# Two adaLN transformer layers: attention with a dense FFN, then a MoE

A Trainium2 kernel in raw Bass, and a series of changes to it. Each change is traced through the code, then its result is given.

The kernel keeps the residual stream of eight batches of 256 tokens in the SBUF tensor `residual` and runs two layers over it, each with attention and a feed-forward part. In layer 0 a call of `turn0` can work on several batches at once: attention of `ia`, the FFN of `jf`, the pending FFN residual of the batch before `jf`, and the first rotations of `nxt`. The sync, GpSimd, scalar, vector and tensor engines each have their own instruction stream. Order between engines comes from semaphores only: `wait(eng, sem, b, per, n)` waits for `b * per + n`, where `per` is the number of increments a batch makes. The eight PSUM banks go by several names, so `ring[0]` serves in turn as `B_Q[0]`, `B_QST[1]` and `B_MAX[1]`, and a handover of a bank between engines rests on these counts.

## The inputs

The reference program's inputs, by name, type and shape:

~~~text
L0_attn_x: float32 [8, 256, 256]
L0_attn_Wq: float32 [256, 256]
L0_attn_Wk: float32 [256, 64]
L0_attn_Wv: float32 [256, 64]
L0_attn_Wo: float32 [256, 256]
L0_ffn_W1: float32 [1024, 256]
L0_ffn_W2: float32 [256, 1024]
L0_ffn_W3: float32 [1024, 256]
L0_c: float32 [8, 256]
L0_wmod: float32 [256, 1536]
L1_attn_Wq: float32 [256, 2048]
L1_attn_bq: float32 [2048]
L1_attn_Wk: float32 [256, 128]
L1_attn_bk: float32 [128]
L1_attn_Wv: float32 [256, 128]
L1_attn_bv: float32 [128]
L1_attn_Wo: float32 [2048, 256]
L1_attn_bo: float32 [256]
L1_ffn_gate_w: float32 [16, 256]
L1_ffn_w13: float32 [16, 352, 256]
L1_ffn_w2: float32 [16, 256, 176]
L1_ffn_sw13: float32 [704, 256]
L1_ffn_sw2: float32 [256, 352]
L1_c: float32 [8, 256]
L1_wmod: float32 [256, 1536]
~~~

## The kernel

This version passes the check below. Parts that the changes do not touch are left out, as marked.

~~~python
from contextlib import ExitStack
import concourse.bass as bass
from concourse import mybir
import numpy as np
F32 = mybir.dt.float32
F32R = mybir.dt.float32r
BF16 = mybir.dt.bfloat16
ALU = mybir.AluOpType
ACT = mybir.ActivationFunctionType
AX = mybir.AxisListType
P = 128
NB = 8
T = 256
D = 256
KC = D // P
TT = T // P
KV = 8
REP = 4
DH = 8
HID = 1024
HT = HID // P
EXP = 16
TOPK = 6
INNER = 176
SHARED = 2 * INNER
MOE = EXP * INNER + SHARED
MT = (MOE + P - 1) // P
# ... lines 28 to 30 left out
EPS = 1e-5
MASK = -1e38
EARLY = 8
BF16_ONE = 0x3f80
NC = EXP + 1
C_ID, C_HAD, C_MASK, C_COS, C_SIN = 0, P, 2 * P, 3 * P, 3 * P + T
C_ONES = C_SIN + T
C_ALL = C_ONES + 1
S_Q = C_ALL
S_K = S_Q + REP * 2 * P
S_ALL = S_K + 2 * 2 * P
# ... lines 42 to 76 left out
def spread(ap, axis, n):
    shape = list(ap.shape)
    shape[axis] = n
    return ap.to_broadcast(shape)
def wait(eng, sem, b, per, n):
    v = b * per + n
    if isinstance(v, int) and v <= 0:
        return
    eng.wait_ge(sem, v)
def stand(eng, turns):
    eng.sem_inc(turns, 1)
class Steps:
    def __init__(self, sem, per):
        self.sem, self.per, self.b, self.n = sem, per, 0, 0
    def start(self, b):
        assert self.n in (0, self.per), (self.sem.name if hasattr(self.sem, "name") else "", self.n, self.per)
        self.b, self.n = b, 0
    def __call__(self, eng, ins, hold=True):
        ins.then_inc(self.sem, 1)
        self.n += 1
        if hold:
            eng.wait_ge(self.sem, self.b * self.per + self.n)
def adaln_two_layers(nc, x, consts, selrows, cT, wmod, wq, wk, wv, wo, w13, w2, wk1, wv1, bcol1, wo1, bo1,
                     gate, moe, gate_rows, out):
    ctx = ExitStack()
    with ctx:
        def sb(name, shape, dt=F32):
            return ctx.enter_context(nc.sbuf_tensor(name, shape, dt))
        def sem(name):
            return ctx.enter_context(nc.semaphore(name))
        XA = sb("residual", [P, NB * TT, D])
        IDT = sb("ident", [P, P])
# ... lines 109 to 114 left out
        GW = sb("gate_w", [P, KC, EXP])
        CT = sb("cond_T", [P, 2, KC, NB])
        CS = sb("cond_silu", [P, 2, KC, NB])
        MODC = sb("mod_cols", [P, 2, NB, 8])
        MB_ = [sb("mod_b_attn", [P, 4]), sb("mod_b_ffn", [P, 4])]
        GB_ = [sb("gate_b_attn", [P, D]), sb("gate_b_ffn", [P, D])]
        IDB = sb("ident_bf16", [P, P], BF16)
        HALF = sb("minus_half", [P, TT])
        ST = [sb("bn_attn", [P, TT, 6]), sb("bn_ffn", [P, TT, 6])]
        MV = [sb("mv_attn", [P, TT, 2]), sb("mv_ffn", [P, TT, 2])]
        VE = [sb("ve_attn", [P, TT]), sb("ve_ffn", [P, TT])]
        RS = [sb("rstd_attn", [P, TT]), sb("rstd_ffn", [P, TT])]
        XN = [sb("xn_attn", [P, TT, D]), sb("xn_ffn", [P, TT, D])]
        HTT = [sb("hT_attn", [P, KC, T]), sb("hT_ffn", [P, KC, T])]
        HFH = sb("hT_ffn_high", [P, KC, T], F32R)
        HFL = sb("hT_ffn_low", [P, KC, T], F32R)
        HB = [sb(f"hid{i}", [P, T]) for i in range(3)]
        HH = [sb(f"hid_high{i}", [P, T], F32R) for i in range(3)]
        HL = [sb(f"hid_low{i}", [P, T], F32R) for i in range(3)]
        def slot(j, per):
            def of(j):
                return 1 if j % 3 == 0 and j == per - 1 else j % 3
            before = j - 1
            while of(before % per) != of(j):
                before -= 1
            return of(j), before
        def aliased(name, shape, *names):
            with nc.sbuf_tensor(name, shape, F32) as t:
                return t
        TW = 4 * P + D
        SETUP = aliased("setup_area", [P, EARLY * 2 * TW])
        WHI_A = sb("moe_high_a", [P, EARLY, TW], F32R)
        RAW_A = aliased("moe_raw_a", [P, EARLY, TW])
        WLO_A = sb("moe_low_a", [P, EARLY, TW], F32R)
        WMOD = SETUP[:, 0:6144].rearrange("p (l k n) -> p l k n", l=2, k=KC)
# ... lines 150 to 152 left out
        SELQK = SETUP[:, 10240:10240 + S_ALL - S_Q]
        layer0 = ExitStack()
        def s0(name, shape, dt=F32):
            return layer0.enter_context(nc.sbuf_tensor(name, shape, dt))
        CON = s0("constants", [P, C_ALL])
# ... lines 158 to 161 left out
        SELQ = s0("sel_q", [P, REP, 2, P], F32R)
        SELK = s0("sel_k", [P, 2, 2, P], F32R)
        WQ = s0("wq", [P, KC, 2, D])
        WK = s0("wk", [P, KC, 2, 64])
        WV = s0("wv", [P, KC, 64])
        WO = s0("wo", [P, KC, D])
# ... lines 168 to 172 left out
        RT = s0("rope_tmp", [P, 2, T])
        QR = s0("qk_rot", [P, 3, T])
        QH = s0("qk_high", [P, 3, T], F32R)
        QL = s0("qk_low", [P, 3, T], F32R)
        QST = s0("q_stack", [P, 2, REP, T], F32R)
        KST = s0("k_stack", [P, 2, T], F32R)
        VA = s0("v_aug", [P, TT, KV, 32])
        NM = s0("minus_max", [P, TT, 2, 4, REP])
        NMS = s0("minus_max_split", [P, TT, 2, 2, 4, REP], F32R)
        NMT = s0("minus_max_T", [32, 2, T], F32)
        PR = [s0("probs0", [P, 6 * T]), s0("probs1", [P, 6 * T])]
        MODR = PR[0][0:NB, :]
        GR = PR[1][0:NB, 0:2 * D].rearrange("b (s d) -> b s d", s=2)
        GT = PR[1][0:NB, 2 * D:4 * D].rearrange("b (s d) -> b s d", s=2)
        OS = s0("ctx_raw", [P, KV, T])
        W2F = OS
        RD = s0("recip_den", [P, TT, KV, REP])
        CX = XN[0]
        CXT = XN[1][:, :, :]
        layer0.close()
        LATE = MT - EARLY
        LOTS = [0, 1, 3, 6, 10, 14, LATE]
        WHI_B = sb("moe_high_b", [P, LATE, TW], F32R)
        RAW_B = aliased("moe_raw_b", [P, LATE, TW])
        WLO_B = sb("moe_low_b", [P, LATE, TW], F32R)
        SELC = sb("sel_expert", [3 * NC, MT * P], BF16)
# ... lines 199 to 203 left out
        SM = sb("softmax1", [P, 8])
        NM1, NMB1, DEN1, RDN1 = SM[:, 0:2], SM[:, 2:4], SM[:, 4:6], SM[:, 6:8]
        LMX = sb("r_max", [P, TT])
        SE = sb("r_exp", [P, TT, EXP])
        ZZ = sb("r_sum", [P, TT])
        RZ = sb("r_rsum", [P, TT])
        S18 = sb("r_scores", [P, TT, EXP + 2])
        M8 = sb("r_top8", [P, TT, 8])
        RP = sb("r_replaced", [P, TT, EXP + 2])
        CW = sb("r_combine", [P, TT, NC])
        CW2 = sb("r_rest", [P, TT, NC])
        WS = sb("r_wsum", [P, TT])
        CSP = sb("r_split", [P, TT, 3, NC], BF16)
        CTT = sb("r_split_T", [3 * NC, T], BF16)
        def moe_tile(j, k, h, rows):
            hi, lo, n = (WHI_A, WLO_A, j) if j < EARLY else (WHI_B, WLO_B, j - EARLY)
            at = (2 * h + k) * P
            return hi[:, n, at:at + rows], lo[:, n, at:at + rows]
        def moe_down(j, rows):
            hi, lo, n = (WHI_A, WLO_A, j) if j < EARLY else (WHI_B, WLO_B, j - EARLY)
            return hi[0:rows, n, 4 * P:TW], lo[0:rows, n, 4 * P:TW]
        PS = ctx.enter_context(nc.psum_tensor("psum", [P, 8, 512], F32))
        SPA = PS[:, 0:2, :].rearrange("p b n -> p (b n)")
        SPB = PS[:, 2, :]
        ring = [PS[:, i, :] for i in range(4)]
        OP = PS[:, 4, :]
        GUP = [PS[:, 5, :], PS[:, 6, :]]
        FO = PS[:, 7, :]
        CTX = [OP, ring[3]]
        B_Q, B_K, B_V = (ring[0], OP), GUP[0], ring[3]
        B_KST, B_QST = ring[1], (ring[3], ring[0], ring[3], ring[3])
        B_MAX = (ring[1], ring[0], ring[2], OP)
        B_NMT = ring[3]
        B_OT = (ring[1], ring[2], ring[3], OP)
        B_XNT, B_CTXT, B_WO = ring[0], ring[1], ring[2]
        CB = OP
        GUP1 = [PS[:, 5, :], PS[:, 6, :], PS[:, 3, :]]
        def bank1(j):
            last = MT - 1
            if j == last:
                return GUP1[1], j - 2
            return GUP1[j % 3], (j - 3 if j >= 3 else {0: last - 3, 1: last, 2: last - 1}[j] - MT)
# ... lines 246 to 256 left out
        def names(layer, which):
            return {n: sem(f"{n}_{layer}{which}") for n in (
                "gate_in", "mv", "rstd", "xn", "xnT", "hT", "hT_split", "x_done")}
        L = [dict(attn=names(0, "a"), ffn=names(0, "f")), dict(attn=names(1, "a"), ffn=names(1, "f"))]
        s = {n: sem(n) for n in (
            "q_ps", "k_ps", "v_ps", "rope_done", "qk_rot", "qk_high", "qk_split", "v_done", "kst_ps", "kst_done", "qst_ps",
            "qst_act", "qst_dve", "s_ps", "max_done", "nm_split", "nmT_ps", "nmT_done",
            "st_ps", "exp_done", "masked", "pv_ps", "o_done", "oT_ps", "ctx_done", "ctxT_ps", "ctxT_done",
            "wo_ps", "wo_read",
# ... lines 266 to 275 left out
        def xtile(b, tt):
            if isinstance(b, int):
                return XA[:, b * TT + tt, :]
            return XA[:, bass.ds(b * TT + tt, 1), :].rearrange("p a d -> p (a d)")
        def xboth(b):
            return XA[:, b * TT:(b + 1) * TT, :] if isinstance(b, int) else XA[:, bass.ds(b * TT, TT), :]
# ... lines 282 to 288 left out
        def before(jf):
            return None if jf is None or (isinstance(jf, int) and jf == 0) else jf - 1
# ... lines 291 to 294 left out
        DVE0_CTX = {0: 4, 1: 5, 3: 6}
        ACT0_CTX = {0: ("tanh", 4), 1: ("high", 4), 2: ("tanh", 5), 3: ("high", 5), 4: ("tanh", 6), 5: ("high", 6)}
        POOL0_CTX = {1: 4, 3: 5, 5: 6}
        def layer1_turns(eng, turn):
            turn(0, None, None)
            turn(1, 0, None)
            with eng.Fori(2, NB) as i:
                turn(i, i - 1, i - 2)
            turn(None, NB - 1, NB - 2)
        STEPS_PE = {2: "xnT", 4: "kv", 6: "scores", 10: "probsT", 12: "ctx", 14: "wo", 17: "xnT2", 19: "logits"}
        STEPS_ACT = {3: "modulate", 18: "modulate2", 5: "kv", 7: "v", 8: "exp", 11: "probsT", 13: "ctx", 20: "route"}
        STEPS_DVE = {0: "mean", 1: "norm", 7: "max", 9: "softmax", 15: "wo", 16: "norm2", 20: "max2", 21: "route"}
        STEPS_POOL = {0: "rstd", 15: "rstd2"}
# ... lines 308 to 316 left out
        def _(sp):
# ... lines 318 to 345 left out
            def gate_row(layer, side, b):
                n = L[layer]["attn" if side == 0 else "ffn"]
                wait(sp, n["x_done"], b, 1, 0)
                src = gate_rows[layer, b:b + 1, side, :] if isinstance(b, int) else \
                    gate_rows[layer, bass.ds(b, 1), side, :]
                sp.dma_start(GB_[side][:, :], spread(src, 0, P)).then_inc(n["gate_in"], 16)
            def turn0(ia, jf, nxt):
                if jf is not None:
                    gate_row(0, 1, jf)
                if ia is not None:
                    gate_row(0, 0, ia)
                    for c in range(2):
                        wait(sp, s["nmT_done"], ia, 2, c + 1)
                        for hl in range(2):
                            row = 3 * DH + hl
                            sp.dma_start(
                                QST[row:P:32, c, :, :].rearrange("g r t -> g (r t)").bitcast(F32),
                                NMT[16 * hl:16 * hl + 16, c, :]).then_inc(rows_in[c], 16)
            def turn1(ia, jf, prev):
                if ia is not None:
                    gate_row(1, 0, ia)
                if prev is not None:
                    store(prev)
                if jf is not None:
                    gate_row(1, 1, jf)
            def store(b):
                wait(sp, L[1]["ffn"]["x_done"], b, 1, 1)
                dst = out[b * T:(b + 1) * T, :] if isinstance(b, int) else out[bass.ds(b * T, T), :]
                sp.dma_start(dst.rearrange("(n p) d -> p n d", p=P), xboth(b)).then_inc(out_stored, 16)
            layer0_turns(sp, turn0)
            sp.wait_ge(L[0]["attn"]["x_done"], NB)
            sp.wait_ge(L[0]["ffn"]["x_done"], NB)
            for n, lot in enumerate(ld_late):
                lo, hi = LOTS[n], LOTS[n + 1]
# ... lines 380 to 386 left out
        def _(po):
            n_ = [0]
            def step(ins):
                n_[0] += 1
                ins.then_inc(pool_setup, 1)
                po.wait_ge(pool_setup, n_[0])
# ... lines 393 to 404 left out
            def low_tile(j, b, per, high, low):
                i, _ = slot(j, per)
                wait(po, s[high], b, per, j + 1)
                po.tensor_tensor(HL[i][:, :], HB[i][:, :], HH[i][:, :].bitcast(F32), ALU.subtract)\
                    .then_inc(s[low], 1)
# ... lines 410 to 434 left out
                def tile(j):
                    if jf is not None:
                        low_tile(j, jf, HT, "high0", "low0")
# ... lines 438 to 463 left out
            layer0_turns(po, turn0)
            def turn1(ia, jf, prev):
                for j in range(MT - 1):
                    if jf is not None:
# ... lines 468 to 481 left out
        def _(act):
# ... lines 483 to 487 left out
            def split_hT(layer, b):
                m = L[layer]["ffn"]
                wait(act, m["hT"], b, 1, 1)
                nc.scalar.activation(HFH[:, :, :], HTT[1][:, :, :], ACT.Copy).then_inc(m["hT_split"], 1)
            def tanh0(b, j):
                wait(act, s["gu0_ps"], b, HT, j + 1)
                i, before = slot(j, HT)
                wait(act, s["low0"], b, HT, before + 1)
                nc.scalar.activation(HB[i][:, :], GUP[j % 2][:, 0:T], ACT.Tanh, scale=0.5).then_inc(s["tanh0"], 1)
            def high_tile(j, b, per, hid, used, high):
                wait(act, s[hid], b, per, j + 1)
                i, before = slot(j, per)
                wait(act, s[used], b, per, before + 1)
                nc.scalar.activation(HH[i][:, :], HB[i][:, :], ACT.Copy).then_inc(s[high], 1)
            def modulate(layer, which, b, bank):
                side = 0 if which == "attn" else 1
                m = L[layer][which]
                wait(act, mod_cols_in[layer][side], b, 1, 1)
                wait(act, m["xnT"], b, 1, 1)
                if which == "ffn":
                    wait(act, m["hT_split"], b, 2, 0)
                for k in range(KC):
                    ins = nc.scalar.activation(HTT[side][:, k, :], bank[:, k * T:(k + 1) * T], ACT.Identity,
                                               scale=MB_[side][:, 2 + k:3 + k], bias=MB_[side][:, k:k + 1])
                ins.then_inc(m["hT"], 1)
            def high_qk(b, c):
                rows = P if c < 2 else 64
                wait(act, s["qk_rot"], b, 3, {2: 1, 0: 2, 1: 3}[c])
                nc.scalar.activation(QH[0:rows, c, :], QR[0:rows, c, :], ACT.Copy).then_inc(s["qk_high"], 1)
            def start0(b):
                high_qk(b, 2)
                high_qk(b, 0)
                wait(act, s["v_ps"], b, 1, 1)
                nc.scalar.activation(VA[:, :, :, 0:DH], B_V[:, 0:2 * 64].rearrange("p (t g d) -> p t g d", t=TT, g=KV),
                                     ACT.Copy).then_inc(s["v_done"], 1)
            def turn0(ia, jf, nxt):
                b = ia
                def tanh(j):
                    if jf is not None:
                        tanh0(jf, j)
                def high(j):
                    if jf is not None:
                        high_tile(j, jf, HT, "hid0", "down0_used", "high0")
                def evac_qst(m):
                    wait(act, s["qst_ps"], b, 4, m + 1)
                    half = slice(0, 2) if m % 2 == 0 else slice(2, 4)
                    nc.scalar.activation(QST[:, m // 2, half, :].rearrange("p r t -> p (r t)"), B_QST[m],
                                         ACT.Copy).then_inc(s["qst_act"], 1)
                def evac_nmT(c):
                    wait(act, s["nmT_ps"], b, 2, c + 1)
                    wait(act, rows_in[c], b, 32, 0)
                    nc.scalar.activation(NMT[:, c, :], B_NMT[0:32, 0:T], ACT.Copy).then_inc(s["nmT_done"], 1)
                if ia is not None:
                    wait(act, s["kst_ps"], b, 1, 1)
                    nc.scalar.activation(KST[:, :, :].rearrange("p c t -> p (c t)"), B_KST, ACT.Identity,
                                         bias=ones24).then_inc(s["kst_done"], 1)
                    evac_qst(0)
                    high_qk(b, 1)
                if jf is not None:
                    modulate(0, "ffn", jf, GUP[1])
                    split_hT(0, jf)
                if ia is not None:
                    tanh(0)
                    evac_qst(2)
                    tanh(1)
                    high(0)
                    evac_qst(3)
                    tanh(2)
                    high(1)
                    high(2)
                    evac_nmT(0)
                    tanh(3)
                    high(3)
                    evac_nmT(1)
                    if isinstance(b, int) and b == 0:
                        act.wait_ge(gates_stored, 32)
                        act.wait_ge(consts_ready, 1)
                    for g in range(KV):
                        wait(act, s["pv_ps"], b, KV, g - 1)
                        wait(act, s["st_ps"], b, 2 * KV, 2 * g + 1)
                        nc.scalar.activation(PR[g % 2][:, 0:4 * T], SPA, ACT.Exp, scale=SC0).then_inc(s["exp_done"], 1)
                        wait(act, s["st_ps"], b, 2 * KV, 2 * g + 2)
                        nc.scalar.activation(PR[g % 2][:, 4 * T:6 * T], SPB, ACT.Exp, scale=SC0).then_inc(s["exp_done"], 1)
                        if g in ACT0_CTX:
                            what, j = ACT0_CTX[g]
                            (tanh if what == "tanh" else high)(j)
                    if nxt is not None:
                        modulate(0, "attn", nxt, B_XNT)
                    tanh(7)
                    wait(act, s["ctxT_ps"], b, 1, 1)
                    nc.scalar.activation(CXT.rearrange("p k t -> p (k t)"), B_CTXT, ACT.Copy)\
                        .then_inc(s["ctxT_done"], 1)
                    high(7)
                    if nxt is not None:
                        start0(nxt)
                else:
                    tanh(0)
                    for j in range(1, HT):
                        tanh(j)
                        high(j - 1)
                    high(HT - 1)
            modulate(0, "attn", 0, ring[3])
            act.wait_ge(consts_ready, 1)
            start0(0)
            layer0_turns(act, turn0)
            def tanh1(b, j):
                bank, _ = bank1(j)
                wait(act, s["gu1_ps"], b, MT, j + 1)
                i, before = slot(j, MT)
                wait(act, s["low1"], b, MT, before + 1)
                nc.scalar.activation(HB[i][:, :], bank[:, 0:T], ACT.Tanh, scale=0.5).then_inc(s["tanh1"], 1)
            def chain(what, b):
                if what == "modulate":
                    modulate(1, "attn", b, ring[0])
                if what == "modulate2":
                    modulate(1, "ffn", b, ring[1])
                if what == "kv":
                    wait(act, s["kv1_ps"], b, 1, 1)
# ... lines 606 to 621 left out
                if what == "route":
                    wait(act, s["lmax"], b, 1, 1)
                    for tt in range(TT):
                        nc.scalar.activation(SE[:, tt, :], ring[2][:, tt * EXP:(tt + 1) * EXP], ACT.Exp, bias=LMX[:, tt:tt + 1],
                                             accum_out=ZZ[:, tt:tt + 1]).then_inc(s["lexp"], 1)
            def turn1(ia, jf, prev):
                if jf is not None:
                    wait(act, s["cT_ps"], jf, 1, 1)
                    if prev is not None:
                        wait(act, s["cb_ps"], prev, MT, MT)
                    nc.scalar.activation(CTT[:, :], ring[0].bitcast(BF16)[0:3 * NC, 0:T], ACT.Copy).then_inc(s["cT_done"], 1)
                    tanh1(jf, 0)
# ... lines 634 to 651 left out
        def _(dve):
            n_ = [0]
            def step(ins):
                n_[0] += 1
                ins.then_inc(dve_setup, 1)
                dve.wait_ge(dve_setup, n_[0])
# ... lines 658 to 670 left out
            def mean(layer, which, b):
# ... lines 672 to 677 left out
                if which == "ffn":
                    wait(dve, L[layer]["attn"]["x_done"], b, 1, 1)
                elif layer == 1:
                    wait(dve, L[0]["ffn"]["x_done"], b, 1, 1)
                stand(dve, turns["dve"])
                for tt in range(TT):
# ... lines 684 to 698 left out
            def low_hT(layer, b):
                m = L[layer]["ffn"]
                wait(dve, m["hT_split"], b, 2, 1)
                dve.tensor_tensor(HFL[:, :, :], HTT[1][:, :, :], HFH[:, :, :].bitcast(F32), ALU.subtract)\
                    .then_inc(m["hT_split"], 1)
            def shifts(layer, which, b):
                side = 0 if which == "attn" else 1
                mc = MODC[:, layer, b:b + 1, 4 * side:4 * side + 4] if isinstance(b, int) else \
                    MODC[:, layer, bass.ds(b, 1), 4 * side:4 * side + 4]
                wait(dve, L[layer][which]["hT"], b, 1, 0)
                dve.tensor_copy(MB_[side][:, :], mc.rearrange("p a c -> p (a c)")).then_inc(mod_cols_in[layer][side], 1)
            def residual(layer, which, b, ps, Y, st, filled, per, read, bias=None):
                m = L[layer][which]
                g = spread(GB_[0 if which == "attn" else 1][:, :].rearrange("p (a d) -> p a d", a=1), 1, TT)
                wait(dve, s[filled], b, per, per)
                wait(dve, m["gate_in"], b, 16, 16)
                src = ps.rearrange("p (t d) -> p t d", t=TT)
                if bias is not None:
                    dve.tensor_tensor(Y, src, spread(bias[:, :].rearrange("p (a d) -> p a d", a=1), 1, TT),
                                      ALU.add).then_inc(s[read], 1)
                    wait(dve, s[read], b, 1, 1)
                    st(dve, dve.tensor_tensor(Y, Y, g, ALU.mult))
                else:
                    dve.tensor_tensor(Y, src, g, ALU.mult).then_inc(s[read], 1)
                    wait(dve, s[read], b, 1, 1)
                dve.tensor_tensor(xboth(b), xboth(b), Y, ALU.add).then_inc(m["x_done"], 1)
            dve.wait_ge(ld_x, 16)
            mean(0, "attn", 0)
# ... lines 727 to 746 left out
                step(dve.tensor_scalar(GT[:, :, :], GT[:, :, :], 0.25, None, ALU.max))
                if l == 1:
                    dve.wait_ge(gates_stored, 16)
                step(dve.tensor_scalar(GR[:, :, :], g, 0.0, 2.0, ALU.is_ge, ALU.mult))
                step(dve.tensor_scalar(GR[:, :, :], GR[:, :, :], -1.0, None, ALU.add))
                dve.tensor_tensor(GR[:, :, :], GR[:, :, :], GT[:, :, :], ALU.mult).then_inc(gr_ready, 1)
            dve.wait_ge(w2_ping, 1)
            for h, src, dst in ((1, W2PING, W2RAW), (2, W2RAW, W2PING), (4, W2PING, W2F[:, :, :])):
                v = src.rearrange("p (n s h) d -> p n s (h d)", s=2, h=h)
                o = dst.rearrange("p (n s h) d -> p n s (h d)", s=2, h=h)
                dve.tensor_tensor(o[:, :, 0, :], v[:, :, 0, :], v[:, :, 1, :], ALU.add)
                ins = dve.tensor_tensor(o[:, :, 1, :], v[:, :, 0, :], v[:, :, 1, :], ALU.subtract)
                if h < 4:
                    step(ins)
                else:
                    ins.then_inc(w2_done, 1)
            a0 = Steps(ch["dve_a0"], 2 + 4)
            f0 = Steps(ch["dve_f0"], HT)
            def rotate(b, c):
                rows, n = (P if c < 2 else 64), {2: 1, 0: 2, 1: 3}[c]
                ps = (B_Q[c] if c < 2 else B_K)[0:rows, :]
                if c < 2:
                    wait(dve, s["q_ps"], b, 2, c + 1)
                else:
                    wait(dve, s["k_ps"], b, 1, 1)
                wait(dve, s["qk_rot"], b, 3, n - 1)
                dve.tensor_tensor(RT[0:rows, 0, :], ps[:, 0:T], cosT[0:rows, :], ALU.mult)
                dve.tensor_tensor(RT[0:rows, 1, :], ps[:, T:2 * T], sinT[0:rows, :], ALU.mult).then_inc(s["rope_done"], 1)
                wait(dve, s["rope_done"], b, 3, n)
                dve.tensor_tensor(QR[0:rows, c, :], RT[0:rows, 0, :], RT[0:rows, 1, :], ALU.add).then_inc(s["qk_rot"], 1)
            def low_qk(b, c):
                rows = P if c < 2 else 64
                wait(dve, s["qk_high"], b, 3, {2: 1, 0: 2, 1: 3}[c])
                dve.tensor_tensor(QL[0:rows, c, :], QR[0:rows, c, :], QH[0:rows, c, :].bitcast(F32),
                                  ALU.subtract).then_inc(s["qk_split"], 1)
            def start0(b):
                rotate(b, 2)
                rotate(b, 0)
                low_qk(b, 2)
                low_qk(b, 0)
            def hidden0(b, j):
                wait(dve, s["tanh0"], b, HT, j + 1)
                hid = HB[slot(j, HT)[0]][:, :]
                f0(dve, dve.scalar_tensor_tensor(hid, hid, 1.0, GUP[j % 2][:, 0:T], ALU.add, ALU.mult))
                dve.tensor_tensor(hid, hid, GUP[j % 2][:, T:2 * T], ALU.mult).then_inc(s["hid0"], 1)
            def residual0(b):
                residual(0, "ffn", b, FO, RT[:, :, :], None, "down0_used", HT, "ffn0_read")
            def turn0(ia, jf, nxt):
                b, prev = ia, before(jf)
                def tile(j):
                    if jf is not None:
                        hidden0(jf, j)
                def maxima(g):
                    c, gg = g // 4, g % 4
                    for u in range(3):
                        n = 3 * g + u
                        wait(dve, s["s_ps"], b, 3 * KV, n + 1)
                        to = NM[:, 0, c, gg, :] if u == 0 else NM[:, 1, c, gg, 2 * u - 2:2 * u]
                        dve.tensor_reduce(to, B_MAX[n % 4].rearrange("p (r t) -> p r t", r=REP if u == 0 else 2),
                                          AX.X, ALU.max, negate=True).then_inc(s["max_done"], 1)
                def split_maxima(c):
                    wait(dve, s["max_done"], b, 3 * KV, 12 * c + 12)
                    wait(dve, s["nmT_ps"], b, 2, c)
                    nm = NM[:, :, c, :, :]
                    a0(dve, dve.tensor_copy(NMS[:, :, c, 0, :, :], nm))
                    dve.tensor_tensor(NMS[:, :, c, 1, :, :], nm, NMS[:, :, c, 0, :, :].bitcast(F32), ALU.subtract)\
                        .then_inc(s["nm_split"], 1)
# ... lines 814 to 816 left out
                if ia is not None:
                    a0.start(b)
                    rotate(b, 1)
                    wait(dve, s["qst_ps"], b, 4, 2)
                    dve.tensor_copy(QST[:, 0, 2:4, :].rearrange("p r t -> p (r t)"), B_QST[1]).then_inc(s["qst_dve"], 1)
                    maxima(0)
                    if jf is not None:
                        norm(0, "ffn", jf)
                    low_qk(b, 1)
                    maxima(1)
                    if prev is not None:
                        residual0(prev)
                    if jf is not None:
                        low_hT(0, jf)
# ... lines 831 to 842 left out
                            tile(4)
                        wait(dve, s["pv_ps"], b, KV, g + 1)
                        dve.tensor_copy(OS[:, g, :], CTX[g % 2][:, 0:T]).then_inc(s["o_done"], 1)
                        if g > 0 and g in DVE0_CTX:
                            tile(DVE0_CTX[g])
                        if g == 3 and nxt is not None:
                            if isinstance(nxt, int) and nxt == 1:
                                dve.wait_ge(ld_x, 32)
                            mean(0, "attn", nxt)
                        if g == 5 and nxt is not None:
                            norm(0, "attn", nxt)
                    for n in range(4):
                        tt, q = n // 2, n % 2
                        wait(dve, s["oT_ps"], b, 4, n + 1)
                        v = B_OT[n].rearrange("p (g r e) -> p g r e", g=4, r=REP)
                        rd = RD[:, tt, 4 * q:4 * q + 4, :]
                        a0(dve, dve.reciprocal(rd, v[:, :, :, DH]))
                        for g in range(4):
                            ins = dve.tensor_tensor(
                                CX[:, tt, (4 * q + g) * 32:(4 * q + g + 1) * 32].rearrange("p (r d) -> p r d", r=REP),
                                v[:, g, :, 0:DH],
                                spread(rd[:, g, :].rearrange("p (r o) -> p r o", o=1), 2, DH), ALU.mult)
                        ins.then_inc(s["ctx_done"], 1)
                    tile(7)
                    if nxt is not None:
                        if prev is not None:
                            wait(dve, L[0]["ffn"]["x_done"], prev, 1, 1)
                        start0(nxt)
                    residual(0, "attn", b, B_WO, XN[0][:, :, :], None, "wo_ps", 1, "wo_read")
                else:
                    norm(0, "ffn", jf)
                    residual0(prev)
                    low_hT(0, jf)
                    for j in range(HT):
                        tile(j)
                    residual0(jf)
            start0(0)
            layer0_turns(dve, turn0)
            a1 = Steps(ch["dve_a1"], 3)
            r1 = Steps(ch["dve_r1"], 14)
            step(dve.memset(S18[:, :, :], -1.0))
            step(dve.memset(CW[:, :, :], 0.5))
            def gated1(b, j):
                if j < MT:
                    bank, _ = bank1(j)
                    wait(dve, s["tanh1"], b, MT, j + 1)
                    hid = HB[slot(j, MT)[0]][:, :]
                    dve.scalar_tensor_tensor(hid, hid, 1.0, bank[:, 0:T], ALU.add, ALU.mult)\
                        .then_inc(s["act1"], 1)
                if j > 0:
                    wait(dve, s["gated1"], b, MT, j)
                    wait(dve, s["cb_ps"], b, MT, j)
# ... lines 895 to 901 left out
            def max2(b):
                wait(dve, s["lg_ps"], b, 1, 1)
                dve.tensor_reduce(LMX[:, :], ring[2][:, 0:TT * EXP].rearrange("p (t e) -> p t e", t=TT), AX.X, ALU.max,
                                  negate=True).then_inc(s["lmax"], 1)
# ... lines 906 to 934 left out
            def chain(what, b):
# ... lines 936 to 957 left out
                if what == "route":
                    route(b, r1)
            def turn1(ia, jf, prev):
                if jf is not None:
                    gated1(jf, 0)
                if prev is not None:
                    residual(1, "ffn", prev, FO, XN[1][:, :, :], None, "down1_used", MT, "ffn1_read")
                for j in range(MT - 1):
                    if jf is not None:
# ... lines 967 to 976 left out
        def _(pe):
# ... lines 978 to 1028 left out
            def gu0(b, j):
# ... lines 1030 to 1035 left out
                for h in range(2):
                    ins = product3(GUP[j % 2][:, h * T:(h + 1) * T],
                                   [((W13H[:, k, h, j * P:(j + 1) * P], W13L[:, k, h, j * P:(j + 1) * P]),
                                     (HFH[:, k, :], HFL[:, k, :])) for k in range(KC)], low)
# ... lines 1040 to 1050 left out
            def proj_q(b, c):
                for h in range(2):
                    for k in range(KC):
                        ins = mm(B_Q[c][:, h * T:(h + 1) * T], WQ[:, k, h, c * P:(c + 1) * P], HTT[0][:, k, :],
                                 start=(k == 0), stop=(k == KC - 1))
                ins.then_inc(s["q_ps"], 1)
# ... lines 1057 to 1063 left out
            def proj_v(b):
                for tt in range(TT):
                    for k in range(KC):
                        ins = mm(B_V[:, tt * 64:(tt + 1) * 64], HTT[0][:, k, tt * P:(tt + 1) * P], WV[:, k, :],
                                 start=(k == 0), stop=(k == KC - 1))
                ins.then_inc(s["v_ps"], 1)
            def turn0(ia, jf, nxt):
                b, prev = ia, before(jf)
                def down0(f, j):
                    down(f, j, "low0", "down0_used", "ffn0_read", HT, (W2HI[:, j, :], W2LO[:, j, :]))
                def parts(n):
                    if jf is not None:
                        for what, j in PE0.get(n, ()):
                            (gu0 if what == "gu" else down0)(jf, j)
# ... lines 1078 to 1080 left out
                if ia is not None:
                    proj_q(b, 1)
                    wait(pe, s["qk_split"], b, 3, 1)
                    for c in range(2):
                        for hl, src in enumerate((QH, QL)):
                            ins = mm(B_KST[:, c * T:(c + 1) * T], SELK[0:64, c, hl, :], src[0:64, 2, :],
                                     start=(hl == 0), stop=(hl == 1))
                    ins.then_inc(s["kst_ps"], 1)
                    def q_stack(m):
                        wait(pe, s["qk_split"], b, 3, 2 if m < 2 else 3)
                        if m == 0:
                            wait(pe, s["v_done"], b, 1, 1)
                        if m > 1:
                            wait(pe, s["qst_act"], b, 3, m - 1)
                        for r2 in range(2):
                            for hl, src in enumerate((QH, QL)):
                                ins = mm(B_QST[m][:, r2 * T:(r2 + 1) * T], SELQ[:, 2 * (m % 2) + r2, hl, :],
                                         src[:, m // 2, :], start=(hl == 0), stop=(hl == 1))
                        ins.then_inc(s["qst_ps"], 1)
                    q_stack(0)
                    q_stack(1)
                    mk = mask_b[:, :].rearrange("p (a s) -> p a s", a=1)
                    def scores(g):
                        c, R = g // 4, slice(32 * (g % 4), 32 * (g % 4) + 3 * DH)
                        if g == 0:
                            wait(pe, s["qst_act"], b, 3, 1)
                            wait(pe, s["qst_dve"], b, 1, 1)
                        if g == 4:
                            wait(pe, s["qst_act"], b, 3, 3)
                        for u in range(3):
                            n = 3 * g + u
                            if n == 0:
                                wait(pe, s["kst_done"], b, 1, 1)
                            elif n == 2:
                                wait(pe, s["wo_read"], b, 1, 0)
                            elif n == 3:
                                wait(pe, s["rope_done"], b, 3, 3)
                            elif n > 3:
                                wait(pe, s["max_done"], b, 3 * KV, n - 3)
                            bank = B_MAX[n % 4]
                            if u == 0:
                                mm(bank.rearrange("p (r t) -> p r t", r=REP), IDB[:, :], spread(mk, 1, REP), start=True,
                                   stop=False, skip_group_check=True)
                                for r in range(REP):
                                    ins = mm(bank[:, r * P:(r + 1) * P], QST[R, c, r, 0:P], KST[R, c, 0:P], start=False,
                                             stop=True, skip_group_check=True)
                            else:
                                mm(bank.rearrange("p (r t) -> p r t", r=2)[:, :, P:T], IDB[:, :], spread(mk, 1, 2),
                                   start=True, stop=False, skip_group_check=True)
                                for r in range(2):
                                    ins = mm(bank[:, r * T:(r + 1) * T], QST[R, c, 2 * u - 2 + r, P:T], KST[R, c, :],
                                             start=False, stop=True, skip_group_check=True)
                            ins.then_inc(s["s_ps"], 1)
                    def maxT(c):
                        wait(pe, s["nm_split"], b, 2, c + 1)
                        if c == 0:
                            wait(pe, s["qst_act"], b, 3, 3)
                        else:
                            wait(pe, s["nmT_done"], b, 2, 1)
                        stand(pe, turns["pe"])
                        for tt in range(TT):
                            ins = nc.tensor.transpose(B_NMT[0:32, tt * P:(tt + 1) * P],
                                                      NMS[:, tt, c, :, :, :].rearrange("p h g r -> p (h g r)").bitcast(F32), ident)
                        ins.then_inc(s["nmT_ps"], 1)
                    scores(0)
                    if prev is not None:
                        down0(prev, HT - 2)
                        down0(prev, HT - 1)
                    if jf is not None:
                        wait(pe, s["hid0"], jf, HT, 0)
                        xnT(0, "ffn", jf, GUP[1])
                    for g in range(1, KV):
                        scores(g)
# ... lines 1154 to 1222 left out
                else:
                    down0(prev, HT - 2)
                    down0(prev, HT - 1)
                    wait(pe, s["hid0"], jf, HT, 0)
                    xnT(0, "ffn", jf, GUP[1])
                    gu0(jf, 0)
                    for j in range(HT):
# ... lines 1230 to 1238 left out
            def gu1(b, j):
# ... lines 1240 to 1245 left out
                if isinstance(b, int) and b == 0:
                    if j >= EARLY:
                        pe.wait_ge(late_done, j - EARLY + 1)
                    elif j == 0:
                        pe.wait_ge(early_done, 2 * EARLY)
                for h in range(2):
# ... lines 1252 to 1254 left out
            def cb(b, j):
                wait(pe, s["hid1"], b, MT, j)
                mm(CB[:, 0:T], SELC[:, j * P:(j + 1) * P], CTT[:, :], start=True, stop=True).then_inc(s["cb_ps"], 1)
            def down1(b, j):
                down(b, j, "low1", "down1_used", "ffn1_read", MT, moe_down(j, P))
            def chain(what, b):
                H = HTT[0]
# ... lines 1262 to 1300 left out
                if what == "logits":
# ... lines 1302 to 1306 left out
                    ins.then_inc(s["lg_ps"], 1)
            def turn1(ia, jf, prev):
                if jf is not None:
                    gu1(jf, 0)
                if prev is not None:
                    down1(prev, MT - 2)
                    down1(prev, MT - 1)
                if jf is not None:
                    wait(pe, s["csplit"], jf, 1, 1)
# ... lines 1316 to 1339 left out
def kernel(**inputs):
# ... lines 1341 to 1344 left out
    def swapped(w):
        w = w.reshape(D, -1, 2, DH // 2)
        return w[:, :, ::-1, :].reshape(D, -1)
    def half(which):
        rows = a["L1_ffn_w13"][:, which * INNER:(which + 1) * INNER, :].reshape(EXP * INNER, D)
        return np.concatenate([rows, a["L1_ffn_sw13"][which * SHARED:(which + 1) * SHARED]])
    def rows(*parts):
        w = np.stack(parts)
        return w.reshape(len(parts), -1, P, w.shape[-1]).transpose(2, 1, 0, 3)
    def one(w):
        return rows(w)[:, :, 0, :]
    def tiles(w):
        return np.concatenate([w, np.zeros((MT * P - MOE, D), w.dtype)]).reshape(MT, P, D)
    def halves(which):
        return tiles(half(which)).transpose(0, 2, 1).reshape(MT, KC, P, P).transpose(2, 0, 1, 3)
# ... lines 1360 to 1382 left out
    args = [nc.dram_tensor(k, v.shape, mybir.dt.from_np(v.dtype), kind="ExternalInput").ap() for k, v in arrays.items()]
    gate_rows = nc.dram_tensor("gate_rows", (2, NB, 2, D), F32, kind="Internal").ap()
    out = nc.dram_tensor("out_x", (NB * T, D), F32, kind="ExternalOutput").ap()
# ... lines 1386 to 1389 left out
~~~

## The check

Each version is built for the chip and then run in the instruction-level simulator with its race detector on. The run must end, and the outputs must be finite and agree with the reference within bounds. A version can fail by a data race (a PSUM bank conflict among them), a semaphore race, a deadlock, NaN or inf, wrong values, a read of memory that it has not written, or a refusal by the build. The simulator fills memory that was never written with NaN and refuses most reads of bytes that still belong to an earlier tile.

## Change 1, to the kernel above

~~~diff
--- before.py
+++ after.py
@@ -865,8 +865,6 @@
                         ins.then_inc(s["ctx_done"], 1)
                     tile(7)
                     if nxt is not None:
-                        if prev is not None:
-                            wait(dve, L[0]["ffn"]["x_done"], prev, 1, 1)
                         start0(nxt)
                     residual(0, "attn", b, B_WO, XN[0][:, :, :], None, "wo_ps", 1, "wo_read")
                 else:
~~~

The change removes the wait on `x_done` of the layer 0 ffn that the vector engine made for `prev` before calling `start0(nxt)` in `turn0`. Two things are to be checked: whether the last read of `RT` in `residual0(prev)` is ordered before `rotate(nxt, 2)` writes `RT`, and whether every reader of the residual rows of `prev` in `XA` still follows their update.

In `residual0(prev)` the buffer `Y` is `RT[:, :, :]`, and its last reader is the add into `xboth(b)` that carries `x_done`. It is issued after `maxima(1)`, in the same turn as `start0(nxt)`. Between them the loop over `n` runs `a0(dve, dve.reciprocal(rd, v[:, :, :, DH]))` four times. `Steps` holds by default and `a0` counts 2 + 4 per batch, so the fourth call parks the vector engine until the count is 6b + 6, which only the fourth reciprocal completes. The Trainium skill, page "PSUM — Partial Sum Buffer", states that VectorE's queue is strict FIFO and that engine-attached updates fire on completion. The add stands in front of that reciprocal, so its reads of `RT` are over before `rotate(nxt, 2)` issues.

`start0` touches `RT`, `QR`, `QH`, `QL` and PSUM banks, and never `XA`. The updated rows of `prev` are taken up by layer 1 through `mean`, whose branch `elif layer == 1:` keeps `wait(dve, L[0]["ffn"]["x_done"], b, 1, 1)`. Those readers still follow the update.

Verdict: it passes the check.

Result: the version passed the check.

## Change 2, on top of change 1

~~~diff
--- before.py
+++ after.py
@@ -1102,18 +1102,19 @@
                         c, R = g // 4, slice(32 * (g % 4), 32 * (g % 4) + 3 * DH)
                         if g == 0:
                             wait(pe, s["qst_act"], b, 3, 1)
-                            wait(pe, s["qst_dve"], b, 1, 1)
                         if g == 4:
                             wait(pe, s["qst_act"], b, 3, 3)
                         for u in range(3):
                             n = 3 * g + u
                             if n == 0:
                                 wait(pe, s["kst_done"], b, 1, 1)
+                            elif n == 1:
+                                wait(pe, s["qst_dve"], b, 1, 1)
                             elif n == 2:
                                 wait(pe, s["wo_read"], b, 1, 0)
                             elif n == 3:
                                 wait(pe, s["rope_done"], b, 3, 3)
-                            elif n > 3:
+                            else:
                                 wait(pe, s["max_done"], b, 3 * KV, n - 3)
                             bank = B_MAX[n % 4]
                             if u == 0:
~~~

The change moves the tensor engine's `qst_dve` wait in `scores` from the start of group 0 to step `n == 1`, and turns the `n > 3` branch into `else`. Two things are to be checked: whether the vector engine's read of `B_QST[1]` ends before step 1 writes `ring[0]`, and whether every `QST` slice that step 0 reads is written before that step.

`B_QST[1]` and `B_MAX[1]` are both `ring[0]`. The vector engine reads that bank in the copy into `QST[:, 0, 2:4, :]`, and the copy itself carries `qst_dve`, once per batch. Step 1 waits for b + 1 before its first matmul, so that read has ended. The `else` starts at n = 4, as `n > 3` did.

Step 0 has g = 0, c = 0 and u = 0, and `for r in range(REP):` reads `QST[R, c, r, 0:P]` for r = 0 to 3. Slices 0 and 1 come from the scalar engine's `evac_qst(0)`, covered by `qst_act` at 3b + 1. In the rows `R` that step 0 reads, slices 2 and 3 come from the vector copy alone. The waits left in `scores` before step 0 are that `qst_act` and `kst_done` at b + 1, both raised by the scalar engine, which waits on `qst_dve` in no printed line.

The copy is released by `qst_ps` at 4b + 2, which `q_stack(1)` gives just before `scores(0)`. The matmul with r = 2 is therefore unordered with the copy and can read slice 2 before it is written: a data race on `QST`.

Verdict: it fails with a data race.

Result: the version failed with a data race.

~~~text
RaceCondition: Single-core race (core 0)
WRITE(q_stack) without proper synchronization with prior op READ(q_stack) which is PE instruction #72, but this WRITE is only synchronized with PE instructions through #68.
Prior Instruction I-4277 :  PE Matmult out=[dt.float32@psum_set+768:[[4096, 128], [1, 128]]] in=[dt.float32r@k_stack_set:[[512, 24], [1, 128]], dt.float32r@q_stack_set+512:[[2048, 24], [1, 128]]] start_tensor_calc=False stop_tensor_calc=True tile_size=(32, 128) tile_position=(0, 0) 
Current Instruction I-2251 : DVE TensorCopy wait:S[qst_ps]>=2 out=[dt.float32r@q_stack_set+512:[[2048, 128], [1, 512]]] in=[dt.float32@psum_set:[[4096, 128], [1, 512]]]  update:S[qst_dve]++1
~~~

## Change 3, to the kernel above

~~~diff
--- before.py
+++ after.py
@@ -541,12 +541,15 @@
                     wait(act, s["kst_ps"], b, 1, 1)
                     nc.scalar.activation(KST[:, :, :].rearrange("p c t -> p (c t)"), B_KST, ACT.Identity,
                                          bias=ones24).then_inc(s["kst_done"], 1)
-                    evac_qst(0)
+                if jf is not None:
+                    modulate(0, "ffn", jf, GUP[1])
+                if ia is not None:
                     high_qk(b, 1)
                 if jf is not None:
-                    modulate(0, "ffn", jf, GUP[1])
                     split_hT(0, jf)
                 if ia is not None:
+                    evac_qst(0)
+                    evac_qst(1)
                     tanh(0)
                     evac_qst(2)
                     tanh(1)
@@ -558,6 +561,7 @@
                     evac_nmT(0)
                     tanh(3)
                     high(3)
+                    tanh(4)
                     evac_nmT(1)
                     if isinstance(b, int) and b == 0:
                         act.wait_ge(gates_stored, 32)
@@ -781,9 +785,7 @@
                                   ALU.subtract).then_inc(s["qk_split"], 1)
             def start0(b):
                 rotate(b, 2)
-                rotate(b, 0)
                 low_qk(b, 2)
-                low_qk(b, 0)
             def hidden0(b, j):
                 wait(dve, s["tanh0"], b, HT, j + 1)
                 hid = HB[slot(j, HT)[0]][:, :]
~~~

The change moves `evac_qst(0)` behind the ffn `modulate`, `high_qk(b, 1)` and `split_hT`, adds `evac_qst(1)` and `tanh(4)` on the scalar engine, and drops `rotate(b, 0)` and `low_qk(b, 0)` from the vector engine's `start0`. Two things are to be checked: whether the `qst_act` increments per batch match its waits, and whether `qk_rot` reaches the value that `high_qk(b, 0)` awaits.

The tensor engine's `qst_act` waits count three increments per batch, from `evac_qst(0)`, `evac_qst(2)` and `evac_qst(3)`. With `evac_qst(1)` there are four, so `q_stack(3)`, waiting for 3b + 2, can be released before `evac_qst(2)` has read `ring[3]`; `evac_qst(1)` also writes the slices that the vector copy writes. `tanh(4)` likewise repeats `ACT0_CTX[0]`. These faults lie in `turn0`, which the scalar engine enters only after `start0(0)`.

Each `rotate` raises `qk_rot` once. The vector engine's `start0(0)` makes one rotation and one `low_qk`, so `qk_rot` and `qk_split` are both 1. In the scalar engine's `start0(0)`, `high_qk(0, 2)` passes at 1 and `high_qk(0, 0)` awaits 2.

The vector engine's next rotation is `rotate(0, 1)` with n = 3. Before its products it waits for `qk_rot` at 3 - 1 = 2, and the second increment is its own sum, behind that wait. The tensor engine stops in `q_stack(0)` at `qk_split` 2, which needs a `low_qk` queued behind the same wait. No engine can make the missing increment.

Verdict: it deadlocks.

Result: the version deadlocked.

~~~text
DeadlockException: Deadlock detected!
simulate(): machine quiescent with 27 timeline(s) still parked — deadlock:
  core 0 I-2257: parked on SemWait { wait: SyncWait { sync_type: semaphore, id: 173, ant_name: Some("qk_rot"), wait_mode: sem_ge_imm, wait_value: Some(2), wait_reg: None }, receive_overhead_ns: 7 }
  core 0 I-2258: parked on DeviceAcquire { device: Engine { engine: DVE, component: WAIT_STAGE }, role: OTHER, parts: DeviceParts { mask: 65535, mode: 0 } }
  core 0 I-2260: parked on DeviceAcquire { device: Engine { engine: DVE, component: WAIT_STAGE }, role: OTHER, parts: DeviceParts { mask: 65535, mode: 0 } }
  core 0 I-2262: parked on DeviceAcquire { device: Engine { engine: DVE, component: WAIT_STAGE }, role: OTHER, parts: DeviceParts { mask: 65535, mode: 0 } }
[cut]
~~~

## Change 4, to the kernel above

This one passes the check and is taken as given; a later change starts from it.

~~~diff
--- before.py
+++ after.py
@@ -1111,11 +1111,13 @@
                             n = 3 * g + u
                             if n == 0:
                                 wait(pe, s["kst_done"], b, 1, 1)
+                            elif n == 1:
+                                wait(pe, s["qst_dve"], b, 1, 1)
                             elif n == 2:
                                 wait(pe, s["wo_read"], b, 1, 0)
                             elif n == 3:
                                 wait(pe, s["rope_done"], b, 3, 3)
-                            elif n > 3:
+                            else:
                                 wait(pe, s["max_done"], b, 3 * KV, n - 3)
                             bank = B_MAX[n % 4]
                             if u == 0:
~~~

## Change 5, on top of change 4

~~~diff
--- before.py
+++ after.py
@@ -1111,8 +1111,6 @@
                             n = 3 * g + u
                             if n == 0:
                                 wait(pe, s["kst_done"], b, 1, 1)
-                            elif n == 1:
-                                wait(pe, s["qst_dve"], b, 1, 1)
                             elif n == 2:
                                 wait(pe, s["wo_read"], b, 1, 0)
                             elif n == 3:
~~~

The change removes the `n == 1` branch with its `qst_dve` wait, so that step 1 of `scores` takes the `else` branch and its `max_done` wait. Two things are to be checked: whether the `max_done` value computed for `n == 1` can be reached in every batch, and whether the vector engine's read of `B_QST[1]` is ordered before step 1 writes `ring[0]`.

For n = 1 the `else` branch awaits `max_done` at 24b + 1 - 3 = 24b - 2. In batch 0 that is -2, and `wait` returns without an instruction when an integer is not above 0. For a later batch, `maxima` raises the semaphore three times for each of 8 groups, so the earlier batches bring it to 24b, two more than is asked. The increment that makes 24b - 2 is the previous batch's reduction n = 21, which read `B_MAX[1]`. Its own wait is for an `s_ps` count of that batch, and it is queued on the vector engine before the present batch's turn, so nothing of the present batch is awaited and the value is reached.

`B_QST[1]` is `ring[0]`, and so is `B_MAX[1]`. The vector copy that reads it carries `qst_dve` itself. `if g == 0:` still holds `wait(pe, s["qst_dve"], b, 1, 1)`, in front of step 0. The Trainium skill, page "TensorE: Matmul & The Clock Gate", states that matmuls stay in program order, so step 1's matmuls come after step 0's, which come after that wait. The read of `ring[0]` has ended before step 1 writes it.

Verdict: it passes the check.

Result: the version passed the check.

## Change 6, to the kernel above

~~~diff
--- before.py
+++ after.py
@@ -769,7 +769,6 @@
                     wait(dve, s["q_ps"], b, 2, c + 1)
                 else:
                     wait(dve, s["k_ps"], b, 1, 1)
-                wait(dve, s["qk_rot"], b, 3, n - 1)
                 dve.tensor_tensor(RT[0:rows, 0, :], ps[:, 0:T], cosT[0:rows, :], ALU.mult)
                 dve.tensor_tensor(RT[0:rows, 1, :], ps[:, T:2 * T], sinT[0:rows, :], ALU.mult).then_inc(s["rope_done"], 1)
                 wait(dve, s["rope_done"], b, 3, n)
~~~

The change removes from `rotate` the vector engine's wait on `qk_rot` for the preceding rotation, which stood before the two products are written to `RT`. Two things are to be checked: whether the `rope_done` wait makes each sum into `QR` read the products of its own call, and whether the preceding sum's reads of `RT` are ordered before the next call overwrites it.

Each call of `rotate` writes two products into `RT`, and the second carries `rope_done`. The order of the calls is c = 2, 0, 1, with n = 1, 2, 3, and the sum into `QR` waits for 3b + n. That value is reached only when this call's second product has completed, and the first stands in front of it in a strict FIFO queue. Each sum therefore reads its own products.

The sum reads both halves of `RT` and raises `qk_rot`. In `start0(b)`, `rotate(b, 0)` follows `rotate(b, 2)` with no vector instruction between. Its one remaining wait before the products is `q_ps` at 2b + 1, which the tensor engine raises in `proj_q`, and `proj_q` has no wait on the sum. Its first product writes `RT[0:128, 0, :]`, while the sum of `rotate(b, 2)` reads `RT[0:64, 0, :]`.

The Trainium skill, page "VectorE: DVE Perf Modes", calls the drain after an operation a start-to-start gap and no data-visibility fence. No semaphore orders that read before this write, so the race detector meets an unsynchronised overwrite of `RT`.

Verdict: it fails with a data race.

Result: the version failed with a data race.

~~~text
RaceCondition: Single-core race (core 0)
WRITE(rope_tmp) without proper synchronization with prior op READ(rope_tmp) which is DVE instruction #48, but this WRITE is only synchronized with DVE instructions through #47.
Prior Instruction I-2233 : DVE TensorTensor wait:S[rope_done]>=1 out=[dt.float32@qk_rot_set+512:[[768, 64], [1, 256]]] in=[dt.float32@rope_tmp_set:[[512, 64], [1, 256]], dt.float32@rope_tmp_set+256:[[512, 64], [1, 256]]] op=AluOpType.add  update:S[qk_rot]++1
Current Instruction I-2235 : DVE TensorTensor wait:S[q_ps]>=1 out=[dt.float32@rope_tmp_set:[[512, 128], [1, 256]]] in=[dt.float32@psum_set:[[4096, 128], [1, 256]], dt.float32@constants_set+384:[[897, 128], [1, 256]]] op=AluOpType.mult 
~~~
